# A change to a kernel

A Trainium2 kernel in raw Bass. Each change is traced through the code before it is run; then its result is given, and at the end why.

## The inputs

From the reference program:

~~~python
kernel_name = 'mk_gnn_resnorm_d4_gnn_r64_a70ec1'
~~~

The reference program's inputs, by name, type and shape:

~~~text
x: float32 [100000, 128]
src: int32 [25000]
dst: int32 [25000]
edge_type_3: int32 [25000]
L0_gnn_W: float32 [128, 128]
L0_gnn_b: float32 [128]
L1_gnn_W1: float32 [128, 128]
L1_gnn_b1: float32 [128]
L1_gnn_W2: float32 [128, 128]
L1_gnn_b2: float32 [128]
L2_gnn_W: float32 [128, 128]
L2_gnn_b: float32 [128]
L2_gnn_gamma: float32 [128]
L2_gnn_beta: float32 [128]
L3_gnn_relation_weights: float32 [3, 128, 128]
L3_gnn_lin_w: float32 [128, 128]
L3_gnn_lin_b: float32 [128]
L3_gnn_ln_gamma: float32 [128]
L3_gnn_ln_beta: float32 [128]
~~~

## The kernel

This version passes the check below. Parts that the changes do not touch are left out, as marked.

~~~python
import numpy as np
import concourse.bass as bass
from concourse import mybir
from concourse.alu_op_type import AluOpType as ALU
from contextlib import ExitStack
F32 = mybir.dt.float32
F16 = mybir.dt.float16
I32 = mybir.dt.int32
ACT = mybir.ActivationFunctionType
P = 128
N = 100000
D = 128
E = 25000
R = 3
G = 8
B = P * G
NB = -(-N // B)
NP = NB * B
LASTP = (N - (NB - 1) * B) // G
ED = G * D
# ... lines 21 to 33 stand in the diff
        def sb(name, shape, dt=F32):
            return ctx.enter_context(nc.sbuf_tensor(name, shape, dt))
        def sem(name):
            return ctx.enter_context(nc.semaphore(name))
        X = nc.dram_tensor("node_state", (NP, D), F32, kind="Internal").ap()
        Z = nc.dram_tensor("edge_sums", (NP + TRASH, D), F32, kind="Internal").ap()
        def batches(a, n):
            return a[0:n * B, :].rearrange("(b p g) f -> b p (g f)", p=P, g=G)
        Xb, Zb = batches(X, NB), batches(Z, NB)
        x_full, out_full = batches(x, NB - 1), batches(out, NB - 1)
        x_last = x[(NB - 1) * B:N, :].rearrange("(p g) f -> p (g f)", g=G)
        out_last = out[(NB - 1) * B:N, :].rearrange("(p g) f -> p (g f)", g=G)
        big = sb("big", [P, T * D])
# ... lines 47 to 61 stand in the diff
        b0B, b2B, blB, g4B, e4B = (sb(f"row_{n}", [P, D]) for n in ("b0", "b2", "bl", "gam4", "bet4"))
        b1C, b3C, g3C, e3C = (sb(f"col_{n}", [P, 1]) for n in ("b1", "b3", "gam3", "bet3"))
        bnA, bnB = sb("bn_scale", [P, 1]), sb("bn_shift", [P, 1])
        bna, bnb = sb("bn_scale_leaky", [P, 1]), sb("bn_shift_leaky", [P, 1])
        ident = sb("ident", [P, P])
        eps = sb("eps", [P, 1])
        raw = sb("edges_raw", [P, 3, T], I32)
        key = sb("edges_key", [P, 2, T])
        eidx = sb("edges_index", [P, 2, T], I32)
        row = sb("edges_row", [P, 2, T])
# ... lines 72 to 85 stand in the diff
        ohc = sb("onehot_col", [P, U, 2 * HC], F16)
        cS, cD = sb("rsqrt_deg_src", [P, 2 * HC]), sb("rsqrt_deg_dst", [P, 2 * HC])
        dg3, rd3 = sb("deg_in", [P, 2 * HC]), sb("recip_deg_in", [P, 2 * HC])
        norms = [dict(six=sb(f"bn_six_{i}", [P, U, G, 6]),
                      **{n: sb(f"{n}_{i}", [P, U, G]) for n in ("mean2", "diff", "var", "sd", "rs", "mean", "shift")})
                 for i in range(2)]
        bns = sb("bn_stats_all", [P, 2 * (NB - 1) + G, 6])
        bnm = sb("bn_mean_var", [P, 2])
        bnt = sb("bn_tmp", [P, 4])
        ps = ctx.enter_context(nc.psum_tensor("ps", [P, 8, 512], F32))
        def pair(i):
# ... lines 97 to 102 stand in the diff
            return table[:, bass.ds(b * G, G)].unsqueeze(2).to_broadcast([P, G, D])
        def per_feature(r):
            return r[:, :].unsqueeze(1).to_broadcast([P, G, D])
        def known(v):
            return isinstance(v, int)
# ... lines 108 to 136 stand in the diff
        N_CONST = 16 + 6
        pool_consts = sem("pool_consts")
        pchain = sem("pool_chain")
        keys_raw = sem("keys_raw")
        keys_padded = sem("keys_padded")
        prep = sem("vector_prep_chain")
        onehot = sem("onehot")
        hist_used = sem("hist_used")
        deg1 = sem("deg_plus_one")
        deg_sqrt = sem("deg_sqrt")
        wT_ps, wT_sb = sem("weights_T_psum"), sem("weights_T_sbuf")
        lat_chain, lat_table = sem("later_chain"), sem("later_table")
        prep_done = sem("prep_done")
        zeros_in = sem("trash_zeroed")
        deg_ready = sem("degrees_ready")
        targets = sem("scatter_indices_ready")
# ... lines 153 to 165 stand in the diff
            return dict(zl=zl, xl=xl, zs=zs, xs=xs, **{n: sem(f"{name}_{n}") for n in names.split()})
        p0 = node_pass("p0", "x_T xT_in proj biased z_out", xl=0, zs=0)
        p1 = node_pass("p1", "v ua dva var sd dvb x_out x_T xT_in proj z_out", zl=0, xl=1, zs=1, xs=0)
        p2 = node_pass("p2", "v x_T xT_in proj z_out", zl=1, zs=2)
# ... lines 170 to 173 left out
        p6 = node_pass("p6", "v xb dva var sd fin1 y gam ua var2 sd2 fin2 o_out", zl=5, xl=4, xs=3)
        fin_chain = [sem(f"fin_chain_{i}") for i in range(3)]
        bn_chain, bn_sd, bn_ready = sem("bn_chain"), sem("bn_sd"), sem("bn_ready")
        block = ctx.enter_context(nc.Block())
# ... lines 178 to 184 stand in the diff
        def after_p2(e):
            all_through(e, z_stored, p2["zs"])
        def after_p3(e):
            all_through(e, z_stored, p3["zs"])
            all_through(e, x_stored, p3["xs"])
        def after_p5(e):
            all_through(e, z_stored, p5["zs"])
            all_through(e, x_stored, p5["xs"])
        @block.sync
        def _(sp):
            for a, s in ((W0n, W0), (Wln, Wl), (W1s, W1), (W2s, W2), (W3s, W3)):
                sp.dma_start(a[:, :], s[:, :]).then_inc(consts_in, 16)
            sp.dma_start(Wrs[:, :].rearrange("i (r o) -> i r o", r=R),
                         Wr.rearrange("r i o -> i r o")).then_inc(consts_in, 16)
            for a, s in ((b0B, b0), (b2B, b2), (blB, bl), (g4B, gam4), (e4B, bet4)):
                sp.dma_start(a[:, :], s.unsqueeze(0).to_broadcast([P, D])).then_inc(consts_in, 16)
            for a, s in ((b1C, b1), (b3C, b3), (g3C, gam3), (e3C, bet3)):
                sp.dma_start(a[:, :], s.rearrange("(p o) -> p o", o=1)).then_inc(consts_in, 16)
            sp.wait_ge(raw_zero, 1)
# ... lines 204 to 210 stand in the diff
                    sp.dma_start(xin[0:LASTP, s, :], x_last).then_inc(xin_in[s], 16)
                else:
                    sp.dma_start(xin[:, s, :], (x_full if from_input else Xb)[b]).then_inc(xin_in[s], 16)
            def load_z(b, s, free):
                wait(sp, free, b - U + 1)
                sp.dma_start(zin[:, s, :], Zb[b]).then_inc(zin_in[s], 16)
            def load_steps(body):
                steps(sp, NB, 1, lambda t, s, live: body(t - 1, (s - 1) % U) if live(t - 1) else None)
            sp.wait_ge(prep_done, 1)
# ... lines 220 to 234 left out
            sp.wait_ge(bn_ready, 1)
# ... lines 236 to 248 left out
            sp.wait_ge(zeros_in, 16)
            all_through(sp, x_stored, p6["xs"])
        @block.gpsimd
        def _(pool):
            n = [0]
            def link(ins):
                n[0] += 1
                ins.then_inc(pchain, 1)
                pool.wait_ge(pchain, n[0])
# ... lines 258 to 267 stand in the diff
                last = nc.gpsimd.affine_select(out=key[:, i, :], in_=key[:, i, :], compare_op=ALU.is_ge,
                                               fill=float(N), base=E - 1, pattern=[[-1, T]], channel_multiplier=-T)
            last.then_inc(keys_padded, 1)
            def gather(layer, table, rows):
# ... lines 272 to 299 stand in the diff
                nc.gpsimd.tensor_tensor(g3(vv[:, s, :]), g3(zin[:, s, :]), per_node(table, b),
                                        ALU.mult).then_inc(q["v"], 1)
            def scale_out(q, b, s, table):
                pool.wait_ge(q["biased"], b + 1)
                nc.gpsimd.tensor_tensor(g3(zo[:, s, :]), g3(zo[:, s, :]), per_node(table, b),
                                        ALU.mult).then_inc(q["z_out"], 1)
            after_p0(pool)
            gather(0, 1, Z[:, :])
# ... lines 308 to 316 left out
            def p3_body(t, s, live):
                pool.wait_ge(zin_in[s], nth(p3["zl"], t, s))
                wait(pool, p3["x_out"], t - U + 1)
                nc.gpsimd.tensor_tensor(g3(vv[:, s, :]), g3(zin[:, s, :]), per_node(cD, t),
                                        ALU.mult).then_inc(p3["v_chain"], 1)
                pool.wait_ge(p3["v_chain"], t + 1)
                nc.gpsimd.tensor_tensor(g3(vv[:, s, :]), g3(vv[:, s, :]), per_feature(b2B),
                                        ALU.add).then_inc(p3["v"], 1)
# ... lines 325 to 329 left out
            def p5_body(t, s, live):
                if live(t - 12):
                    scale_out(p5, t - 12, s, dg3)
                if live(t - 3):
                    b, q = t - 3, (s - 3) % U
                    pool.wait_ge(p5["hT"], b + 1)
                    nc.gpsimd.tensor_tensor(hl[:, q, :], hl[:, q, :], vv[:, q, :], ALU.subtract).then_inc(p5["leaky"], 1)
# ... lines 337 to 342 left out
            def p6_body(t, s, live):
                if live(t - 4):
                    b, q = t - 4, (s - 4) % U
                    pool.wait_ge(p6["y"], b + 1)
                    nc.gpsimd.tensor_tensor(g3(zo[:, q, :]), g3(zo[:, q, :]), per_feature(g4B),
                                            ALU.mult).then_inc(p6["gam"], 1)
                if live(t - 4):
                    b, q = t - 4, (s - 4) % U
                    pool.wait_ge(xin_in[q], nth(p6["xl"], b, q))
                    nc.gpsimd.tensor_tensor(g3(xin[:, q, :]), g3(xin[:, q, :]), per_feature(e4B),
                                            ALU.add).then_inc(p6["xb"], 1)
# ... lines 354 to 357 left out
        def _(act):
            act.wait_ge(wT_ps, 1)
            nc.scalar.activation(W0s[:, :], ps[:, 6, 0:D], ACT.Copy)
            nc.scalar.activation(Wls[:, :], ps[:, 6, D:2 * D], ACT.Copy).then_inc(wT_sb, 1)
            act.wait_ge(deg1, 1)
            nc.scalar.activation(cS[:, :], cS[:, :], ACT.Sqrt).then_inc(deg_sqrt, 1)
            def evac(q, b, s, func, bias):
                act.wait_ge(q["x_T"], b + 1)
                wait(act, q["proj"], b - U + 1)
                if bias is None:
                    bank = 2 if q is p5 else s % 2
                    nc.scalar.activation(xT[:, s, :], pair_flat(bank), func).then_inc(q["xT_in"], 1)
                else:
                    nc.scalar.activation(xT[:, s, :], pair_flat(s % 2), func, bias=bias).then_inc(q["xT_in"], 1)
            def root(q, b, s, norm, var_sem, sd_sem, free):
                act.wait_ge(var_sem, b + 1)
                wait(act, free, b - U + 1)
                nc.scalar.activation(norm["sd"][:, s, :], norm["var"][:, s, :], ACT.Sqrt, bias=eps[:, 0:1],
                                     scale=1.0 / D).then_inc(sd_sem, 1)
            def project_out(q, b, s, table):
                act.wait_ge(q["proj"], b + 1)
                freed(act, z_stored, q["zs"], b, s)
                for g in range(G):
                    last = nc.scalar.activation(zo[:, s, g * D:(g + 1) * D], pair(2 + s % 2)[:, g, :], ACT.Copy,
                                                scale=table[:, bass.ds(b * G + g, 1)])
                last.then_inc(q["z_out"], 1)
            def store_z(q, b, s):
                act.wait_ge(q["z_out"], b + 1)
                act.dma_start(Zb[b], zo[:, s, :]).then_inc(z_stored[s], 16)
            def store_x(q, b, s):
                act.wait_ge(q["x_out"], b + 1)
# ... lines 389 to 424 stand in the diff
                if live(t):
                    evac(p0, t, s, ACT.Copy, None)
            act.wait_ge(prep_done, 1)
            steps(act, NB, 3, p0_body)
# ... lines 429 to 432 left out
            def mid(q, table):
                def body(t, s, live):
                    if live(t):
                        root(q, t, s, norms[0], q["var"], q["sd"], q["x_out"])
                    if live(t - 2):
                        evac(q, t - 2, (s - 2) % U, ACT.Copy, None)
                        store_x(q, t - 2, (s - 2) % U)
                    if live(t - 4):
                        project_out(q, t - 4, (s - 4) % U, table)
                        store_z(q, t - 4, (s - 4) % U)
# ... lines 443 to 464 left out
            def p5_body(t, s, live):
                if live(t - 9):
                    evac(p5, t - 9, (s - 9) % U, ACT.Copy, None)
                if live(t - 2):
                    b, q = t - 2, (s - 2) % U
                    act.wait_ge(p5["v_T"], b + 1)
                    wait(act, p5["h_back"], b - U + 1)
                    nc.scalar.activation(hl[:, q, :], pair_flat(0), ACT.Relu, bias=bnB[:, 0:1], scale=bnA[:, 0:1])
                    nc.scalar.activation(vv[:, q, :], pair_flat(0), ACT.Relu, bias=bnb[:, 0:1],
                                         scale=bna[:, 0:1]).then_inc(p5["hT"], 1)
# ... lines 475 to 484 left out
            def normalise(dst_, src_, norm, s):
                for g in range(G):
                    last = nc.scalar.activation(dst_[:, s, g * D:(g + 1) * D], src_[:, s, g * D:(g + 1) * D],
                                                ACT.Identity, bias=norm["shift"][:, s, g:g + 1],
                                                scale=norm["rs"][:, s, g:g + 1])
                return last
            def p6_body(t, s, live):
                if live(t - 3):
                    b, q = t - 3, (s - 3) % U
                    act.wait_ge(p6["fin1"], b + 1)
                    wait(act, p6["ua"], b - U + 1)
                    normalise(zo, vv, norms[0], q).then_inc(p6["y"], 1)
                if live(t - 8):
# ... lines 498 to 502 left out
                    if known(b) and b == NB - 1:
                        act.dma_start(out_last, xo[0:LASTP, q, :]).then_inc(x_stored[q], 16)
# ... lines 505 to 510 left out
            steps(act, NB, 8, p6_body)
        @block.vector
        def _(dve):
            n = [0]
            def link(ins):
                n[0] += 1
                ins.then_inc(prep, 1)
                dve.wait_ge(prep, n[0])
# ... lines 519 to 524 stand in the diff
            for r in range(R):
                nc.vector.tensor_scalar(typm[:, r, :], raw[:, 2, :], float(r), None, ALU.is_equal)
            dve.wait_ge(pool_consts, 1)
            nc.vector.tensor_copy(trash[:, :], trash_i[:, :])
            nc.vector.tensor_copy(ch[:, :], ci[:, :])
            dve.wait_ge(keys_padded, 1)
            link(nc.vector.tensor_copy(eidx[:, :, :], key[:, :, :]))
            nc.vector.tensor_scalar(tmpi[:, 0, :, :], eidx[:, :, :], 3, P - 1, ALU.logical_shift_right,
# ... lines 533 to 541 left out
            def one_hots(i):
                def body(t, s, live):
                    wait(dve, hist_used, i * T + t - U + 1)
                    nc.vector.tensor_scalar(ohp[:, s, :], ch[:, 0:P], row[:, i, bass.ds(t, 1)], None, ALU.is_equal)
                    nc.vector.tensor_scalar(ohc[:, s, :], ch[:, :], col[:, i, bass.ds(t, 1)], None,
                                            ALU.is_equal).then_inc(onehot, 1)
                steps(dve, T, 0, body)
                dve.wait_ge(hist_used, (i + 1) * T)
# ... lines 550 to 554 left out
            nc.vector.tensor_scalar(halves(cS), hist(0), 1.0, None, ALU.add).then_inc(deg1, 1)
            dve.wait_ge(deg_sqrt, 1)
            nc.vector.reciprocal(cS[:, :], cS[:, :]).then_inc(prep_done, 1)
            def dst_degrees():
                one_hots(1)
                nc.vector.tensor_scalar(halves(cD), hist(1), 1.0, None, ALU.add).then_inc(deg1, 1)
# ... lines 561 to 564 left out
            def scatter_indices(i):
                dve.wait_ge(lat_table, (i + 1) * NG)
                link(nc.vector.tensor_scalar(later[:, i, :], later[:, i, :], 1.0, None, ALU.min))
                link(nc.vector.tensor_tensor(tgt[:, :], trash[:, :], key[:, i, :], ALU.subtract))
                link(nc.vector.tensor_tensor(tgt[:, :], tgt[:, :], later[:, i, :], ALU.mult))
                link(nc.vector.tensor_tensor(tgt[:, :], tgt[:, :], key[:, i, :], ALU.add))
# ... lines 571 to 619 stand in the diff
                    last = nc.vector.bn_stats(six[:, s, g, :], a[:, g, :])
                last.then_inc(chain, 1)
                dve.wait_ge(chain, b * 3 + 1)
                nc.vector.tensor_tensor(diff[:, s, :], six[:, s, :, 1], six[:, s, :, 4], ALU.subtract)
                nc.vector.tensor_tensor(mean2[:, s, :], six[:, s, :, 1], six[:, s, :, 4], ALU.add)
                nc.vector.tensor_tensor(var[:, s, :], six[:, s, :, 2], six[:, s, :, 5], ALU.add).then_inc(chain, 1)
                dve.wait_ge(chain, b * 3 + 2)
                nc.vector.tensor_tensor(diff[:, s, :], diff[:, s, :], diff[:, s, :], ALU.mult)
                nc.vector.tensor_scalar(norm["mean"][:, s, :], mean2[:, s, :], 0.5, None, ALU.mult).then_inc(chain, 1)
                dve.wait_ge(chain, b * 3 + 3)
                nc.vector.scalar_tensor_tensor(out=var[:, s, :], in0=diff[:, s, :], scalar=D / 4.0, in1=var[:, s, :],
                                               op0=ALU.mult, op1=ALU.add).then_inc(done, 1)
            def norm_out(q, b, s, a=vv):
# ... lines 633 to 635 left out
                wait(dve, q["x_T"], b - U + 1)
                freed(dve, x_stored, q["xs"], b, s)
                dve.wait_ge(q["dvb"], b + 1)
                for g in range(G):
                    last = nc.vector.tensor_scalar(xo[:, s, g * D:(g + 1) * D], a[:, s, g * D:(g + 1) * D],
                                                   norm["mean"][:, s, g:g + 1], norm["rs"][:, s, g:g + 1],
                                                   ALU.subtract, ALU.mult)
                last.then_inc(q["x_out"], 1)
            def biased(q, b, s, bias, bank):
                dve.wait_ge(q["proj"], b + 1)
                freed(dve, z_stored, q["zs"], b, s)
                nc.vector.tensor_tensor(g3(zo[:, s, :]), pair(bank), per_feature(bias), ALU.add).then_inc(q["biased"], 1)
            def p0_body(t, s, live):
                biased(p0, t, s, b0B, 2 + s % 2)
                dve.wait_ge(p0["biased"], t + 1)
                nc.vector.tensor_tensor(g3(zo[:, s, :]), g3(zo[:, s, :]), per_node(cS, t), ALU.mult).then_inc(p0["z_out"], 1)
# ... lines 652 to 657 left out
            def p1_body(t, s, live):
                if live(t):
                    dve.wait_ge(p1["v"], t + 1)
                    dve.wait_ge(xin_in[s], nth(p1["xl"], t, s))
                    nc.vector.scalar_tensor_tensor(out=vv[:, s, :], in0=vv[:, s, :], scalar=0.0, in1=xin[:, s, :],
                                                   op0=ALU.max, op1=ALU.add).then_inc(p1["ua"], 1)
# ... lines 664 to 694 left out
            def p4_body(t, s, live):
                dve.wait_ge(p4["x_T"], t + 1)
                if known(t) and t == NB - 1:
                    for g in range(G):
                        last = nc.vector.bn_stats(bns[:, 2 * (NB - 1) + g, :], pair(s)[:, g, 0:LASTP])
                else:
                    for h in range(2):
                        last = nc.vector.bn_stats(bns[:, bass.ds(t * 2 + h, 1), :].rearrange("p a e -> p (a e)"),
# ... lines 703 to 746 left out
            def p6_body(t, s, live):
# ... lines 748 to 755 left out
                if live(t - 1):
                    b, q = t - 1, (s - 1) % U
                    dve.wait_ge(p6["v"], b + 1)
                    wait(dve, p6["fin1"], b - U + 1)
                    ln_stats(g3(vv[:, q, :]), b, q, norms[0], p6["dva"], p6["var"])
                if live(t - 5):
# ... lines 762 to 764 left out
                    wait(dve, p6["o_out"], b - U + 1)
                    nc.vector.tensor_tensor(xT[:, q, :], zo[:, q, :], xin[:, q, :], ALU.add).then_inc(p6["ua"], 1)
# ... lines 767 to 770 left out
        def _(pe):
# ... lines 772 to 774 left out
            nc.tensor.transpose(ps[:, 6, D:2 * D], Wln[:, :], ident[:, :]).then_inc(wT_ps, 1)
            def histogram(i):
                def count(t, s, first, final):
                    pe.wait_ge(onehot, i * T + t + 1)
                    for h in range(2):
                        last = nc.tensor.matmul(ps[:, 4 + 2 * i + h, 0:HC], ohp[:, s, :],
                                                ohc[:, s, h * HC:(h + 1) * HC], start=first, stop=final)
                    last.then_inc(hist_used, 1)
# ... lines 783 to 790 left out
            def key_rows(s, bank, done):
                for k in range(K):
                    last = nc.tensor.transpose(ps[:, bank, k * P:(k + 1) * P],
                                               kslot[:, s, k:k + 1].to_broadcast([P, P]), ident[:, :])
                last.then_inc(done, 1)
            pe.wait_ge(prep_done, 1)
            def transpose_batch(a, bank, done):
                for g in range(G):
                    last = nc.tensor.transpose(pair(bank)[:, g, :], a[:, g * D:(g + 1) * D], ident[:, :])
                last.then_inc(done, 1)
            def project(q, b, s, weight, bank, free, lag):
                pe.wait_ge(q["xT_in"], b + 1)
                wait(pe, free, b - lag + 1)
                for g in range(G):
                    last = nc.tensor.matmul(pair(bank)[:, g, :], xT[:, s, g * D:(g + 1) * D], weight[:, :],
                                            start=True, stop=True)
# ... lines 807 to 854 stand in the diff
                        a(t, s)
                        wait(pe, q["xT_in"], t - 2 + 1)
                        transpose_batch(ring(q)[:, s, :], s % 2, q["x_T"])
                    if live(t - 2):
                        project(q, t - 2, (s - 2) % U, weight, 2 + s % 2, free, 2)
                steps(pe, NB, 2, body)
            def ring(q):
                return xin if q is p0 else vv if q is p2 else xo
            plain(p0, lambda t, s: pe.wait_ge(xin_in[s], nth(p0["xl"], t, s)), W0s, p0["biased"])
# ... lines 864 to 879 left out
            def p4_body(t, s, live):
                pe.wait_ge(p4["v"], t + 1)
                wait(pe, p4["stats"], t - U + 1)
# ... lines 883 to 885 left out
            def p5_body(t, s, live):
                if live(t - 8):
                    pe.wait_ge(p5["x_out"], t - 8 + 1)
                    wait(pe, p5["xT_in"], t - 8)
# ... lines 890 to 892 left out
                if live(t - 4):
                    pe.wait_ge(p5["leaky"], t - 4 + 1)
                    wait(pe, p5["ua"], t - 4)
                    transpose_batch(hl[:, s, :], 1, p5["h_back"])
                if live(t - 1):
                    b, q = t - 1, (s - 1) % U
                    pe.wait_ge(p5["v"], b + 1)
                    wait(pe, p5["hT"], b)
# ... lines 901 to 922 left out
~~~

## The check

Each version is built for the chip and then run in the instruction-level simulator with its race detector on. The run must end, and the outputs must be finite and agree with the reference within bounds. A version can fail by a data race, a semaphore race, a deadlock, NaN or inf, wrong values, a read of memory that it has not written, or a refusal by the build. The simulator fills memory that was never written with NaN and refuses most reads of bytes that still belong to an earlier tile. The race detector takes semaphore waits and drains, with what follows from them, as order. Queue order serves between TensorE's matmuls and transposes, except in the row-tile case below; on another engine it does not order a compute instruction's write after an earlier compute instruction's read, whatever the distance. It also counts as data races, when nothing orders them, two engines on one PSUM bank and 32-partition quadrant, reads included; two matmuls from different row tiles of one tiling mode into one bank and quadrant; and two Pool instructions in which different Q7 cores both read or both write the same 16 partitions, the cores being counted from each operand's start partition. A wait on an engine's compute instruction covers its earlier compute instructions. Most reads of SBUF or PSUM bytes last written under another tensor's name are refused, padding included.

## Change 1, to the kernel above

~~~diff
--- before.py
+++ after.py
@@ -21,13 +21,16 @@
 T = -(-E // P)
 EFULL = E // T
 EREST = E - EFULL * T
-K = 4
+K = 2
 NG = T // K
-TRASH = K * P
+TT = 2 * K
+TRASH = TT * P
 HC = NB * G // 2
 U = 4
+UE = 8
+M = 4
 EPS = 1e-5
-assert T % K == 0 and LASTP * G + (NB - 1) * B == N and (T - EREST) > 0
+assert T % TT == 0 and LASTP * G + (NB - 1) * B == N and (T - EREST) > 0
 def build(nc, x, src, dst, edge_type, W0, b0, W1, b1, W2, b2, W3, b3, gam3, bet3, Wr, Wl, bl, gam4, bet4, out):
     ctx = ExitStack()
     with ctx:
@@ -47,15 +50,17 @@
         zin, xin, vv, xo, xT, zo = (big[:, i * U * ED:(i + 1) * U * ED].rearrange("p (s e) -> p s e", s=U)
                                     for i in range(6))
         messages = big[:, :].rearrange("p (g e) -> p g e", e=K * D)
-        gat = sb("gathered_rows", [P, U, K * D])
-        gatT = sb("gathered_rows_T", [P, 2, K * D])
-        relmsg = sb("relation_messages", [P, 2, K * D])
-        same = sb("same_target", [P, 2, K, K * P])
+        gat = sb("gathered_rows", [P, UE, K * D])
+        gatT = sb("gathered_rows_T", [P, M, K * D])
+        relmsg = sb("relation_messages", [P, M, K * D])
+        matrices = sb("same_target", [P, 2 * M * K * K * P])
+        same, carry = (matrices[:, i * M * K * K * P:(i + 1) * M * K * K * P].rearrange(
+            "p (a k e) -> p a k e", a=M, k=K) for i in range(2))
         sca = gat
-        hl = same[:, :, :, :].rearrange("p a k e -> p (a k e)").rearrange("p (s e) -> p s e", s=U)
-        gidx = sb("gather_index_slot", [P, U, K], I32)
-        sidx = sb("scatter_index_slot", [P, U, K], I32)
-        kslot = sb("key_slot", [P, U, K])
+        hl = matrices[:, :].rearrange("p (s e) -> p s e", s=U)
+        gidx = sb("gather_index_slot", [P, UE, K], I32)
+        sidx = sb("scatter_index_slot", [P, UE, K], I32)
+        kslot = sb("key_slot", [P, UE, K])
         W0n, Wln = sb("W0_natural", [P, D]), sb("Wl_natural", [P, D])
         W0s, W1s, W2s, W3s, Wls = (sb(f"weight_{n}", [P, D]) for n in ("0", "1", "2", "3", "l"))
         Wrs = sb("weight_relations", [P, R * D])
@@ -72,14 +77,16 @@
         col = sb("edges_col", [P, 2, T])
         tmpi = sb("tmp_int", [P, 2, 2, T], I32)
         later = sb("later_same_target", [P, 2, T])
-        latg = sb("later_slot", [P, U, 2, K])
+        final = sb("last_of_group", [P, 2, T])
+        latg = sb("later_slot", [P, M, 2, K])
+        latn = sb("later_next_slot", [P, M, K])
         sidxt = sb("scatter_index", [P, 2, T], I32)
         trash_i = sb("trash_int", [P, T], I32)
         trash = sb("trash", [P, T])
         tgt = sb("target", [P, T])
         typm = sb("type_mask", [P, R, T])
-        after = sb("after_mask", [P, P])
-        scr = sb("scratch", [P, K * P])
+        after_mask = sb("after_mask", [P, P])
+        scr = sb("scratch", [P, TT * P])
         ci = sb("column_int", [P, 2 * HC], I32)
         ch = sb("column_half", [P, 2 * HC], F16)
         ohp = sb("onehot_row", [P, U, P], F16)
@@ -97,6 +104,10 @@
             return ps[:, 2 * i:2 * i + 2, :].rearrange("p a (h f) -> p (a h) f", f=D)
         def pair_flat(i):
             return ps[:, 2 * i:2 * i + 2, :].rearrange("p a e -> p (a e)")
+        def half(bank, q):
+            return ps[:, bank, q % 2 * K * D:(q % 2 + 1) * K * D]
+        def sums_of(layer, q):
+            return half(2, q) if layer == 4 else ps[:, 2 + q % 2, 0:K * D]
         def g3(a):
             return a.rearrange("p (g f) -> p g f", g=G)
         def per_node(table, b):
@@ -108,29 +119,36 @@
         def wait(eng, s, v):
             if not known(v) or v > 0:
                 eng.wait_ge(s, v)
-        def steps(eng, n, skew, body):
-            head = min(n, U * -(-(skew + U) // U))
-            rounds = (n - head) // U
+        def steps(eng, n, skew, body, slots=U):
+            head = min(n, slots * -(-(skew + slots) // slots))
+            rounds = (n - head) // slots
             for t in range(head):
-                body(t, t % U, lambda b: 0 <= b < n)
+                body(t, t % slots, lambda b: 0 <= b < n)
             if rounds:
                 with eng.Fori(0, rounds) as i:
-                    for u in range(U):
-                        body(i * U + (head + u), u, lambda b: True)
-            for t in range(head + rounds * U, n + skew):
-                body(t, t % U, lambda b: 0 <= b < n)
-        def nth(j, b, s, n=NB, unit=16):
-            return j * -(-(n - s) // U) * unit + (b - s) * (unit // U) + unit
-        def all_through(eng, ring, j, n=NB, unit=16):
-            for s in range(U):
-                eng.wait_ge(ring[s], (j + 1) * -(-(n - s) // U) * unit)
-        def freed(eng, ring, j, b, s, n=NB, unit=16):
-            if not known(b) or b >= U:
-                eng.wait_ge(ring[s], nth(j, b - U, s, n, unit))
+                    for u in range(slots):
+                        body(i * slots + (head + u), u, lambda b: True)
+            for t in range(head + rounds * slots, n + skew):
+                body(t, t % slots, lambda b: 0 <= b < n)
+        def nth(j, b, s, n=NB, unit=16, slots=U):
+            return j * -(-(n - s) // slots) * unit + (b - s) * (unit // slots) + unit
+        def all_through(eng, ring, j, n=NB, unit=16, slots=U):
+            for s in range(slots):
+                eng.wait_ge(ring[s], (j + 1) * -(-(n - s) // slots) * unit)
+        def freed(eng, ring, j, b, s, n=NB, unit=16, slots=U):
+            if not known(b) or b >= slots:
+                eng.wait_ge(ring[s], nth(j, b - slots, s, n, unit, slots))
         def group(layer, b, s):
-            return nth(layer, b, s, NG, 16 * K)
-        def sems(name):
-            return [sem(f"{name}_{s}") for s in range(U)]
+            return nth(layer, b, s, NG, 16 * K, UE)
+        def group_freed(eng, ring, layer, b, s):
+            freed(eng, ring, layer, b, s, NG, 16 * K, UE)
+        def all_groups(eng, ring, layer):
+            all_through(eng, ring, layer, NG, 16 * K, UE)
+        def at(layer):
+            return dict(targets=1, matrices=2, sums=4) if layer < 4 else dict(
+                gT=3, gT_in=4, targets=5, relations=5, matrices=6, first_type=6, other_types=7, sums=8)
+        def sems(name, slots=U):
+            return [sem(f"{name}_{s}") for s in range(slots)]
         zin_in, xin_in, z_stored, x_stored = sems("zin_in"), sems("xin_in"), sems("z_stored"), sems("x_stored")
         raw_zero = sem("raw_zero")
         consts_in = sem("consts_in")
@@ -153,13 +171,13 @@
         key_slot = sem("key_slot_in")
         begun = sem("indirect_group_begun")
         gidx_in = sem("gather_index_in")
-        gathered = sems("gathered")
+        gathered = sems("gathered", UE)
         keyR = sem("keyR")
         same_in = sem("same_in")
         grouped = sem("grouped")
         msg_in = sem("message_in")
         sca_in = sem("scatter_rows_in")
-        scattered = sem("scattered")
+        scattered = sems("scattered", UE)
         gatT_ps, gatT_sb, rel_ps, rel_in, rel_chain = (sem(n) for n in (
             "gatheredT_psum", "gatheredT_sbuf", "relations_psum", "relation_msg_in", "relation_chain"))
         def node_pass(name, names, zl=0, xl=0, zs=0, xs=0):
@@ -178,7 +196,7 @@
         def after_p0(e):
             all_through(e, z_stored, p0["zs"])
         def after_edges(e, layer):
-            e.wait_ge(scattered, 16 * T * (layer + 1))
+            all_groups(e, scattered, layer)
         def after_p1(e):
             all_through(e, z_stored, p1["zs"])
             all_through(e, x_stored, p1["xs"])
@@ -204,7 +222,7 @@
             for i, s in enumerate((src, dst, edge_type)):
                 sp.dma_start(raw[0:EFULL, i, :], s[0:EFULL * T].rearrange("(p t) -> p t", t=T)).then_inc(consts_in, 16)
                 sp.dma_start(raw[EFULL:EFULL + 1, i, 0:EREST], s[EFULL * T:E].unsqueeze(0)).then_inc(consts_in, 16)
-            sp.dma_start(Z[NP:NP + TRASH, :].rearrange("(p k) f -> p (k f)", k=K), scr[:, :]).then_inc(zeros_in, 16)
+            sp.dma_start(Z[NP:NP + TRASH, :].rearrange("(p k) f -> p (k f)", k=TT), scr[:, :]).then_inc(zeros_in, 16)
             def load_x(b, s, free, from_input):
                 wait(sp, free, b - U + 1)
                 if from_input and known(b) and b == NB - 1:
@@ -258,10 +276,10 @@
             link(nc.gpsimd.memset(ident[:, :], 0.0))
             link(nc.gpsimd.affine_select(out=ident[:, :], in_=ident[:, :], compare_op=ALU.not_equal, fill=1.0, base=0,
                                          pattern=[[-1, P]], channel_multiplier=1))
-            link(nc.gpsimd.memset(after[:, :], 1.0))
-            link(nc.gpsimd.affine_select(out=after[:, :], in_=after[:, :], compare_op=ALU.is_gt, fill=0.0,
+            link(nc.gpsimd.memset(after_mask[:, :], 1.0))
+            link(nc.gpsimd.affine_select(out=after_mask[:, :], in_=after_mask[:, :], compare_op=ALU.is_gt, fill=0.0,
                                          base=0, pattern=[[1, P]], channel_multiplier=-1))
-            nc.gpsimd.iota(trash_i[:, :], pattern=[[0, NG], [P, K]], base=NP, channel_multiplier=1)
+            nc.gpsimd.iota(trash_i[:, :], pattern=[[0, T // TT], [P, TT]], base=NP, channel_multiplier=1)
             nc.gpsimd.iota(ci[:, :], pattern=[[1, 2 * HC]], base=0, channel_multiplier=0).then_inc(pool_consts, 1)
             pool.wait_ge(keys_raw, 1)
             for i in range(2):
@@ -272,28 +290,33 @@
                 def body(t, s, live):
                     base = layer * NG
                     wait(pool, gidx_in, base + t + 1)
-                    wait(pool, grouped, base + t - U + 1)
+                    if layer < 4:
+                        wait(pool, grouped, base + t - UE + 1)
+                    else:
+                        wait(pool, gatT_ps, t - UE + 1)
                     pool.sem_inc(begun, 1)
                     for k in range(K):
                         nc.gpsimd.indirect_dma_start(
                             out=gat[:, s, k * D:(k + 1) * D], out_offset=None, in_=rows,
                             in_offset=bass.IndirectOffsetOnAxis(ap=gidx[:, s, k:k + 1], axis=0)).then_inc(gathered[s], 16)
-                steps(pool, NG, 0, body)
+                steps(pool, NG, 0, body, UE)
             def scatter(layer):
-                all_through(pool, gathered, layer, NG, 16 * K)
+                all_groups(pool, gathered, layer)
                 if layer == 0:
                     pool.wait_ge(zeros_in, 16)
                 def body(t, s, live):
                     base = layer * NG
                     wait(pool, sca_in, base + t + 1)
-                    wait(pool, scattered, (base + t) * 16 * K)
+                    if not known(t) or t >= 2:
+                        q = (s - 2) % UE
+                        pool.wait_ge(scattered[q], group(layer, t - 2, q))
                     pool.sem_inc(begun, 1)
                     for k in range(K):
                         nc.gpsimd.indirect_dma_start(
                             out=Z[:, :], out_offset=bass.IndirectOffsetOnAxis(ap=sidx[:, s, k:k + 1], axis=0),
                             in_=sca[:, s, k * D:(k + 1) * D], in_offset=None,
-                            compute_op=ALU.add).then_inc(scattered, 16)
-                steps(pool, NG, 0, body)
+                            compute_op=ALU.add).then_inc(scattered[s], 16)
+                steps(pool, NG, 0, body, UE)
             def scale(q, b, s, table, free):
                 pool.wait_ge(zin_in[s], nth(q["zl"], b, s))
                 wait(pool, free, b - U + 1)
@@ -389,36 +412,37 @@
                 act.dma_start(Xb[b], xo[:, s, :]).then_inc(x_stored[s], 16)
             def edges(layer):
                 base = layer * NG
-                lag = 3 if layer == 4 else 2
+                after = at(layer)
                 def body(t, s, live):
-                    if live(t - lag):
-                        b, q = t - lag, (s - lag) % U
+                    if layer == 4 and live(t - after["gT_in"]):
+                        b, q = t - after["gT_in"], (s - after["gT_in"]) % UE
+                        act.wait_ge(gatT_ps, b + 1)
+                        wait(act, rel_ps, b - M + 1)
+                        nc.scalar.activation(gatT[:, q % M, :], half(3, q), ACT.Copy).then_inc(gatT_sb, 1)
+                    if layer == 4 and live(t - after["first_type"]):
+                        b, q = t - after["first_type"], (s - after["first_type"]) % UE
+                        act.wait_ge(rel_ps, b + 1)
+                        wait(act, grouped, base + b - M + 1)
+                        for k in range(K):
+                            last = nc.scalar.activation(relmsg[:, q % M, k * D:(k + 1) * D],
+                                                        ps[:, 4 + q % 2 * K + k, 0:D], ACT.Copy,
+                                                        scale=typm[:, 0, bass.ds(b * K + k, 1)])
+                        last.then_inc(rel_in, 1)
+                    if live(t - after["sums"]):
+                        b, q = t - after["sums"], (s - after["sums"]) % UE
                         act.wait_ge(grouped, base + b + 1)
                         nc.scalar.activation(messages[:, bass.ds(b, 1), :].rearrange("p a e -> p (a e)"),
-                                             ps[:, 2 + q % 2 if layer < 4 else 2, :], ACT.Copy).then_inc(msg_in, 1)
-                    if layer == 4 and live(t - 2):
-                        b, q = t - 2, (s - 2) % U
-                        act.wait_ge(rel_ps, b + 1)
-                        wait(act, grouped, base + b - 2 + 1)
-                        for k in range(K):
-                            last = nc.scalar.activation(relmsg[:, q % 2, k * D:(k + 1) * D], ps[:, 4 + k, 0:D],
-                                                        ACT.Copy, scale=typm[:, 0, bass.ds(b * K + k, 1)])
-                        last.then_inc(rel_in, 1)
-                    if layer == 4 and live(t - 1):
-                        b, q = t - 1, (s - 1) % U
-                        act.wait_ge(gatT_ps, b + 1)
-                        wait(act, rel_ps, b - 2 + 1)
-                        nc.scalar.activation(gatT[:, q % 2, :], ps[:, 3, :], ACT.Copy).then_inc(gatT_sb, 1)
-                steps(act, NG, lag, body)
-                all_through(act, gathered, layer, NG, 16 * K)
+                                             sums_of(layer, q), ACT.Copy).then_inc(msg_in, 1)
+                steps(act, NG, after["sums"], body, UE)
+                all_groups(act, gathered, layer)
                 act.wait_ge(msg_in, base + NG)
                 act.wait_ge(targets, min(layer, 1) + 1)
                 def copies(t, s, live):
-                    wait(act, scattered, (base + t - U + 1) * 16 * K)
+                    group_freed(act, scattered, layer, t, s)
                     nc.scalar.activation(sidx[:, s, :], sidxt[:, min(layer, 1), bass.ds(t * K, K)], ACT.Copy)
                     nc.scalar.activation(sca[:, s, :], messages[:, bass.ds(t, 1), :].rearrange("p a e -> p (a e)"),
                                          ACT.Copy).then_inc(sca_in, 1)
-                steps(act, NG, 0, copies)
+                steps(act, NG, 0, copies, UE)
             def p0_body(t, s, live):
                 if live(t - 3):
                     store_z(p0, t - 3, (s - 3) % U)
@@ -519,6 +543,7 @@
             nc.vector.memset(raw[:, :, :], 0)
             nc.vector.memset(eps[:, :], EPS)
             nc.vector.memset(latg[:, :, :, :], 0.0)
+            nc.vector.memset(latn[:, :, :], 0.0)
             nc.vector.memset(scr[:, :], 0.0).then_inc(raw_zero, 1)
             dve.wait_ge(consts_in, 16 * (15 + 6))
             nc.vector.tensor_copy(key[:, :, :], raw[:, 0:2, :]).then_inc(keys_raw, 1)
@@ -571,49 +596,73 @@
                 nc.vector.tensor_copy(sidxt[:, i, :], tgt[:, :]).then_inc(targets, 1)
             def edges(layer, gi, ki):
                 base = layer * NG
+                after = at(layer)
                 def body(t, s, live):
-                    if live(t):
-                        freed(dve, gathered, layer, t, s, NG, 16 * K)
-                        nc.vector.tensor_copy(gidx[:, s, :], eidx[:, gi, bass.ds(t * K, K)]).then_inc(gidx_in, 1)
-                        wait(dve, keyR, base + t - U + 1)
-                        nc.vector.tensor_copy(kslot[:, s, :], key[:, ki, bass.ds(t * K, K)]).then_inc(key_slot, 1)
-                    if live(t - 1):
-                        b, q = t - 1, (s - 1) % U
-                        dve.wait_ge(keyR, base + b + 1)
-                        wait(dve, grouped, base + b - 2 + 1)
-                        for k in range(K):
-                            mine = key[:, ki, bass.ds(b * K + k, 1)]
-                            if layer > 1:
-                                last = nc.vector.tensor_scalar(same[:, q % 2, k, k * P:], ps[:, q % 2, k * P:],
-                                                               mine, None, ALU.is_equal)
-                                continue
-                            nc.vector.scalar_tensor_tensor(
-                                out=scr[:, k * P:(k + 1) * P], in0=ps[:, q % 2, k * P:(k + 1) * P], scalar=mine, in1=after[:, :],
-                                op0=ALU.is_equal, op1=ALU.mult, accum_out=latg[:, q, 0, k:k + 1])
-                            last = nc.vector.tensor_scalar(same[:, q % 2, k, k * P:(k + 1) * P],
-                                                           ps[:, q % 2, k * P:(k + 1) * P], mine, None, ALU.is_equal)
-                            if k < K - 1:
-                                last = nc.vector.tensor_scalar(
-                                    same[:, q % 2, k, (k + 1) * P:], ps[:, q % 2, (k + 1) * P:], mine, 0.0,
-                                    ALU.is_equal, ALU.add, accum_out=latg[:, q, 1, k:k + 1])
-                        last.then_inc(same_in, 1)
-                        if layer <= 1:
-                            dve.wait_ge(same_in, base + b + 1)
-                            nc.vector.tensor_tensor(later[:, ki, bass.ds(b * K, K)], latg[:, q, 0, :],
-                                                    latg[:, q, 1, :], ALU.add).then_inc(lat_table, 1)
-                    if layer == 4 and live(t - 2):
-                        b, q = t - 2, (s - 2) % U
+                    if layer == 4 and live(t - after["other_types"]):
+                        b, q = t - after["other_types"], (s - after["other_types"]) % UE
                         dve.wait_ge(rel_in, b + 1)
                         for r in range(1, R):
                             if r > 1:
                                 dve.wait_ge(rel_chain, b * (R - 1) + (r - 1))
                             for k in range(K):
-                                m = relmsg[:, q % 2, k * D:(k + 1) * D]
+                                m = relmsg[:, q % M, k * D:(k + 1) * D]
                                 last = nc.vector.scalar_tensor_tensor(
-                                    out=m, in0=ps[:, 4 + k, r * D:(r + 1) * D],
+                                    out=m, in0=ps[:, 4 + q % 2 * K + k, r * D:(r + 1) * D],
                                     scalar=typm[:, r, bass.ds(b * K + k, 1)], in1=m, op0=ALU.mult, op1=ALU.add)
                             last.then_inc(rel_chain, 1)
-                steps(dve, NG, 2 if layer == 4 else 1, body)
+                    if live(t):
+                        group_freed(dve, gathered, layer, t, s)
+                        nc.vector.tensor_copy(gidx[:, s, :], eidx[:, gi, bass.ds(t * K, K)]).then_inc(gidx_in, 1)
+                        wait(dve, keyR, base + t - UE + 1)
+                        nc.vector.tensor_copy(kslot[:, s, :], key[:, ki, bass.ds(t * K, K)]).then_inc(key_slot, 1)
+                    if live(t - after["matrices"]):
+                        b, q = t - after["matrices"], (s - after["matrices"]) % UE
+                        first = known(b) and b == 0
+                        m = q % M
+                        dve.wait_ge(keyR, base + b + 1)
+                        wait(dve, grouped, base + b - M + 1)
+                        for k in range(K):
+                            mine = key[:, ki, bass.ds(b * K + k, 1)]
+                            if layer > 1:
+                                last = nc.vector.tensor_scalar(same[:, m, k, k * P:], ps[:, q % 2, k * P:K * P],
+                                                               mine, None, ALU.is_equal)
+                                continue
+                            nc.vector.scalar_tensor_tensor(
+                                out=scr[:, k * P:(k + 1) * P], in0=ps[:, q % 2, k * P:(k + 1) * P], scalar=mine,
+                                in1=after_mask[:, :], op0=ALU.is_equal, op1=ALU.mult, accum_out=latg[:, m, 0, k:k + 1])
+                            last = nc.vector.tensor_scalar(same[:, m, k, k * P:(k + 1) * P],
+                                                           ps[:, q % 2, k * P:(k + 1) * P], mine, None, ALU.is_equal)
+                            if k < K - 1:
+                                last = nc.vector.tensor_scalar(
+                                    same[:, m, k, (k + 1) * P:], ps[:, q % 2, (k + 1) * P:K * P], mine, 0.0,
+                                    ALU.is_equal, ALU.add, accum_out=latg[:, m, 1, k:k + 1])
+                        if not first:
+                            if layer <= 1:
+                                dve.wait_ge(lat_table, base + b)
+                            for k in range(K):
+                                its = key[:, ki, bass.ds((b - 1) * K + k, 1)]
+                                flag = final[:, ki, bass.ds((b - 1) * K + k, 1)]
+                                if layer > 1:
+                                    last = nc.vector.tensor_scalar(carry[:, m, k, :], ps[:, q % 2, 0:K * P], its,
+                                                                   flag, ALU.is_equal, ALU.mult)
+                                else:
+                                    last = nc.vector.scalar_tensor_tensor(
+                                        out=carry[:, m, k, :], in0=ps[:, q % 2, 0:K * P], scalar=its,
+                                        in1=flag.to_broadcast([P, K * P]), op0=ALU.is_equal, op1=ALU.mult,
+                                        accum_out=latn[:, m, k:k + 1])
+                        last.then_inc(same_in, 1)
+                        if layer <= 1:
+                            dve.wait_ge(same_in, base + b + 1)
+                            nc.vector.tensor_tensor(later[:, ki, bass.ds(b * K, K)], latg[:, m, 0, :],
+                                                    latg[:, m, 1, :], ALU.add).then_inc(lat_chain, 1)
+                            dve.wait_ge(lat_chain, base + b + 1)
+                            last = nc.vector.tensor_scalar(final[:, ki, bass.ds(b * K, K)],
+                                                           later[:, ki, bass.ds(b * K, K)], 0.0, None, ALU.is_equal)
+                            if not first:
+                                before = later[:, ki, bass.ds((b - 1) * K, K)]
+                                last = nc.vector.tensor_tensor(before, before, latn[:, m, :], ALU.add)
+                            last.then_inc(lat_table, 1)
+                steps(dve, NG, max(after["matrices"], after["sums"] - 1 if layer == 4 else 0), body, UE)
             def ln_stats(a, b, s, norm, chain, done):
                 six, mean2, diff, var = norm["six"], norm["mean2"], norm["diff"], norm["var"]
                 for g in range(G):
@@ -807,48 +856,53 @@
                 last.then_inc(q["proj"], 1)
             def edges(layer, ki):
                 base = layer * NG
-                lag = 3 if layer == 4 else 2
+                after = at(layer)
                 def body(t, s, live):
-                    if live(t - lag):
-                        b, q = t - lag, (s - lag) % U
+                    if live(t - after["sums"]):
+                        b, q = t - after["sums"], (s - after["sums"]) % UE
                         if layer == 4:
                             pe.wait_ge(rel_chain, (b + 1) * (R - 1))
-                            rows, bank = relmsg[:, q % 2, :], 2
-                            wait(pe, msg_in, base + b)
+                            rows = relmsg[:, q % M, :]
                         else:
                             pe.wait_ge(gathered[q], group(layer, b, q))
-                            rows, bank = gat[:, q, :], 2 + q % 2
-                            wait(pe, msg_in, base + b - 2 + 1)
+                            rows = gat[:, q, :]
                         pe.wait_ge(same_in, base + b + 1)
+                        wait(pe, msg_in, base + b)
+                        first = known(b) and b == 0
                         for j in range(K):
+                            to = sums_of(layer, q)[:, j * D:(j + 1) * D]
                             for k in range(j + 1):
-                                last = nc.tensor.matmul(ps[:, bank, j * D:(j + 1) * D],
-                                                        same[:, q % 2, k, j * P:(j + 1) * P],
-                                                        rows[:, k * D:(k + 1) * D], start=k == 0, stop=k == j)
+                                last = nc.tensor.matmul(to, same[:, q % M, k, j * P:(j + 1) * P],
+                                                        rows[:, k * D:(k + 1) * D], start=k == 0, stop=first and k == j)
+                            for k in range(0 if first else K):
+                                last = nc.tensor.matmul(to, carry[:, q % M, k, j * P:(j + 1) * P],
+                                                        big[:, bass.ds(((b - 1) * K + k) * D, D)],
+                                                        start=False, stop=k == K - 1)
                         last.then_inc(grouped, 1)
-                    if layer == 4 and live(t - 2):
-                        b, q = t - 2, (s - 2) % U
+                    if layer == 4 and live(t - after["gT"]):
+                        b, q = t - after["gT"], (s - after["gT"]) % UE
+                        pe.wait_ge(gathered[q], group(layer, b, q))
+                        wait(pe, gatT_sb, b - 2 + 1)
+                        for k in range(K):
+                            last = nc.tensor.transpose(half(3, q)[:, k * P:(k + 1) * P], gat[:, q, k * D:(k + 1) * D],
+                                                       ident[:, :])
+                        last.then_inc(gatT_ps, 1)
+                    if live(t - after["targets"]):
+                        b, q = t - after["targets"], (s - after["targets"]) % UE
+                        wait(pe, same_in, base + b - 2 + 1)
+                        if layer <= 1:
+                            wait(pe, lat_table, base + b - 2 + 1)
+                        pe.wait_ge(key_slot, base + b + 1)
+                        key_rows(q, q % 2, keyR)
+                    if layer == 4 and live(t - after["relations"]):
+                        b, q = t - after["relations"], (s - after["relations"]) % UE
                         pe.wait_ge(gatT_sb, b + 1)
-                        wait(pe, rel_chain, b * (R - 1))
+                        wait(pe, rel_chain, (b - 1) * (R - 1))
                         for k in range(K):
-                            last = nc.tensor.matmul(ps[:, 4 + k, 0:R * D], gatT[:, q % 2, k * P:(k + 1) * P],
+                            last = nc.tensor.matmul(ps[:, 4 + q % 2 * K + k, 0:R * D], gatT[:, q % M, k * P:(k + 1) * P],
                                                     Wrs[:, :], start=True, stop=True)
                         last.then_inc(rel_ps, 1)
-                    if layer == 4 and live(t - 1):
-                        b, q = t - 1, (s - 1) % U
-                        pe.wait_ge(gathered[q], group(layer, b, q))
-                        wait(pe, gatT_sb, b)
-                        for k in range(K):
-                            last = nc.tensor.transpose(ps[:, 3, k * P:(k + 1) * P], gat[:, q, k * D:(k + 1) * D],
-                                                       ident[:, :])
-                        last.then_inc(gatT_ps, 1)
-                    if live(t):
-                        wait(pe, same_in, base + t - 2 + 1)
-                        if layer <= 1:
-                            wait(pe, lat_table, base + t - 2 + 1)
-                        pe.wait_ge(key_slot, base + t + 1)
-                        key_rows(s, s % 2, keyR)
-                steps(pe, NG, lag, body)
+                steps(pe, NG, after["sums"], body, UE)
             def plain(q, a, weight, free):
                 def body(t, s, live):
                     if live(t):
~~~

### Trace

1. The hunks in order.
- Constants: K=2, NG=98, TT=4, TRASH=512, UE=8, M=4.
- Buffers: gat and the index slots get UE slots. gatT and relmsg get M. `matrices` holds same and carry, and hl views it. New: final, latn. latg is resized, scr keeps 512 columns, after becomes after_mask.
- Helpers: `half`, `sums_of`, `steps`/`nth`/`freed` with slots, `group_freed`, `all_groups`, lag table `at`.
- Semaphores: gathered and scattered become 8-slot lists, and after_edges follows.
- SP/Pool: the trash zeroing and trash_i use TT, gather has a layer-4 wait, and scatter waits for group t-2.
- ACT: edges are reordered by lag, with sums_of, half(3,q) and banks 4-7.
- DVE: latn memset, carry matrices, final, and lat_chain/lat_table.
- PE: carry matmuls, half(3,q) transposes, and relations in banks 4 + q%2*2 + k.

2. Shapes. T=196, and 196 % 4 = 0. matrices is 2·4·2·2·128 = 4096 floats, as the old same was (2·4·512). Each half is 4 × 2 × 256, and hl is 4 × 1024. gat is 8·256 = 2048 floats, unchanged. final adds 392 floats, 1568 bytes, which is small. The zeroing DMA views 512 rows as 128 × 4·128, which matches scr.

3. Loops. With skew 4 and slots 8, head = 8·ceil(12/8) = 16, rounds = (98-16)//8 = 10, and the tail starts at 96. Skew 8 also gives head 16. Group 0 therefore always meets a known b, so `first` is true only there. Slot arithmetic `(s - lag) % UE` gives b mod 8, and q%4 and q%2 follow from it. `nth`: unit 32, 32//8 = 4 per unit step of b, so 32 per 8 groups. Slots 0 and 1 hold 13 groups and the rest 12, as ceil((98-s)/8) says. Counts agree.

4. Does overlapping scatter t with t-1 add twice to one Z row? Group b adds carry·message(b-1), and `nc.vector.tensor_tensor(before, before, latn[:, m, :], ALU.add)` makes a final edge of b-1 non-final when b has its key. It then goes to trash. Trash rows go by tile mod 4, so neighbouring groups use disjoint rows, and group t-2 is waited for by `pool.wait_ge(scattered[q], group(layer, t - 2, q))`. The rows are distinct.

5. DVE chain, layers 0 and 1. The carry reads final of b-1 after `dve.wait_ge(lat_table, base + b)`. latn is read after same_in base+b+1. later[b] is read for final after lat_chain base+b+1. Rewriting latg slot m at b+4 follows the lat_chain wait of b, and scr rewrites follow same_in of the previous group. The latn memset precedes raw_zero, then the SP loads, then the consts_in wait. One lat_table increment per group matches `(i + 1) * NG`. Both pointer scalars of the layer>1 tensor_scalar are fp32, and only in0 is PSUM. lat_chain's other users, if any, are not printed. This chain closes.

6. Accumulation in the sums. For j=0 the matmuls are same (start), carry 0, carry 1. Only afterwards does j=1 start and clear the bank's bits, so no open group loses its bits. The carry's read of big for b-1 is guarded by `wait(pe, msg_in, base + b)`, and that also keeps ACT out of bank 2 in layer 4, where both halves share the bank.

7. Deadlock in layers 0-3? PE step t needs same_in of t-3 (DVE step t-1), which needs keyR of t-3 (PE step t-2) and grouped of t-7 (PE step t-3). ACT's message t-5 needs PE step t-1. Pool's gather t needs grouped t-8. Every dependency points backwards, so there is no cycle.

8. Layer 4, banks 4-7. Group b writes 4 + b%2·2 + {0,1} after rel_chain (b-1)·2, meaning group b-2 is finished. ACT's read precedes rel_in, which precedes rel_chain. Group b-1 lies in the other two banks. relmsg and gatT reuse is guarded by grouped b-3 and rel_ps b-3.

9. Layer 4, bank 3. PE writes `half(3, q)[:, k * P:(k + 1) * P]` after gathered and `wait(pe, gatT_sb, b - 2 + 1)`. The old form was `wait(pe, gatT_sb, b)`, one group at a time over the whole bank. `half` returns `ps[:, bank, q % 2 * K * D:...]`: columns 0:256 for even q and 256:512 for odd q, in the same bank 3 and on all partitions. ACT reads `half(3, q)` after `act.wait_ge(gatT_ps, b + 1)`. Does anything order ACT's read of group b-1 before PE's transposes of group b?

10. First trips. PE at t=3 transposes group 0 into columns 0:256 and increments gatT_ps to 1. PE at t=4 takes group 1: gathered[1], then gatT_sb ≥ 0, which `wait` skips. Its transposes write columns 256:512. ACT at t=4 is released by gatT_ps ≥ 1 and reads columns 0:256. PE's earlier work at t=4 contains no sums (those begin at t=8), no targets and no relations (both begin at t=5). gathered[1] comes from Pool, which depends on gidx_in and not on ACT. Nothing orders the two.

11. Middle trip, PE t=20: sums for 12 wait msg_in for group 11, done at ACT step 19. The transpose of 17 waits gatT_sb ≥ 16, covering groups 0 to 15. ACT's read of 16 belongs to ACT step 20 and is uncovered. The relations wait for group 15 comes after and covers no more. At the last, group 97 likewise waits only for 95 to be evacuated. The Trainium skill's PSUM page says a TensorE write and a ScalarE read in one bank and quadrant collide even on disjoint columns.

12. Other places in layer 4: key banks 0/1 alternate with same_in b-1, and gat reuse is guarded by gatT_ps t-7. No further fault shows.

13. Weighing: scatter overlap, carry and counts close. The bank-3 halves do not: PE's transposes of group b and ACT's copy of group b-1 share bank 3 with no ordering wait, on every trip from group 1 on. The expected first failure is a data race by bank conflict.

Verdict before the run: it fails with a data race (chance of passing: 4 in 100).

### Result

The version failed with a data race.

~~~text
PsumBankConflict: PSUM bank conflict (core 0): PE WRITE(ps) and the earlier Activation READ(ps) both use PSUM bank 3, partitions 0-31, and nothing orders them: the earlier instruction is Activation instruction #4514 and engine PE is only synchronized with Activation instructions through #4508.
Prior Instruction I-6581 : ACT Activation wait:S[gatheredT_psum]>=1 out=[dt.float32@gathered_rows_T_set:[[1024, 128], [1, 256]]] in=[dt.float32@ps_set+1536:[[4096, 128], [1, 256]], 0, 1, 0] func=ActivationFunctionType.Copy  update:S[gatheredT_sbuf]++1
Current Instruction I-19377 :  PE Matmult wait:S[gathered_1]>=1696 out=[dt.float32@ps_set+1792:[[4096, 128], [1, 128]]] in=[dt.float32@ident_set:[[128, 128], [1, 128]], dt.float32@gathered_rows_set+256:[[2048, 128], [1, 128]]] start_tensor_calc=True stop_tensor_calc=True is_transpose=True tile_size=(128, 128) tile_position=(0, 0) 
~~~

## Trying a fix

Steps 9 to 11 found this fault. PE's Matmult at `ps_set+1792` is group 1's transpose, released by `gathered_1` at 1696; Activation #4514 reads group 0 at `ps_set+1536`. PE knows Activation only through #4508. Bank 3 needs `gatT_sb` to reach b first; layer 4 spares no bank.

~~~diff
--- before.py
+++ after.py
@@ -883,5 +883,5 @@
                         b, q = t - after["gT"], (s - after["gT"]) % UE
                         pe.wait_ge(gathered[q], group(layer, b, q))
-                        wait(pe, gatT_sb, b - 2 + 1)
+                        wait(pe, gatT_sb, b)
                         for k in range(K):
                             last = nc.tensor.transpose(half(3, q)[:, k * P:(k + 1) * P], gat[:, q, k * D:(k + 1) * D],
~~~

Group b's transposes now follow ACT's copy of group b-1, and that copy already follows the transposes it reads. The new risk is a cycle: PE step t waits for the first copy of ACT step t, which needs `gatT_ps` from PE step t-1, `rel_ps` from step t-3, and ACT step t-1, whose last need is `grouped` from PE step t-1. All point backwards. Banks 2 and 4 to 7 recount clean; only later layer 4 work or left-out lines could still hide a fault. Chance of passing: 90 in 100.

The patched version passed the check.

The run confirms the cause and the wait of one group; the patched version was not run on a chip. The patch cures the fault: group b-1 is copied out before group b is transposed. It gives up the overlap of ACT's copy with the next group's transposes in bank 3, so the alternating halves there no longer buy one. The printed lines show no other place to mend.

## Why change 1 failed

The rule that decides is the check's: two engines on one PSUM bank and 32-partition quadrant must be ordered, reads included, and `half` changes only the columns. Before the change `wait(pe, gatT_sb, b)` protected these lines. A chip would be harmed too whenever the two accesses overlap in time: by the Trainium skill's PSUM page, disjoint columns of one bank and quadrant still collide.

The trace in hindsight. Steps 9 to 11 decided it, and the recount of heads, slot counts and trip values agrees with the code. The message names the pair of step 10.

Step 5 left other users of `lat_chain` open because those lines are not printed. The patched version passes with that chain, the scatter overlap of step 4 and the carry matmuls of step 6 untouched, so the check finds no fault in them. It also bears out that the halves of bank 2 needed no mending, as step 6 had found.

To carry over. When a change splits a PSUM bank into column halves to double-buffer between TensorE and another engine and loosens the wait by one group, check the bank and quadrant of the write and the pending read, not the columns.
